# A change to a kernel

A Trainium2 kernel in raw Bass. Each change is traced through the code before it is run; then its result is given, and at the end why.

## The inputs

From the reference program:

~~~python
kernel_name = 'mk_hybrid_d1_jaxref_r8_fc9cd8'
~~~

The reference program's inputs, by name, type and shape:

~~~text
L0_attn_a_x: float32 [1, 1024, 256]
L0_attn_a_wq: float32 [2048, 256]
L0_attn_a_wk: float32 [512, 256]
L0_attn_a_wv: float32 [512, 256]
L0_attn_a_wo: float32 [256, 2048]
L0_attn_b_in_proj_w: float32 [1156, 256]
L0_attn_b_conv_w: float32 [640, 4]
L0_attn_b_conv_b: float32 [640]
L0_attn_b_dt_bias: float32 [4]
L0_attn_b_A_log: float32 [4]
L0_attn_b_D: float32 [4]
L0_attn_b_norm_w: float32 [512]
L0_attn_b_out_proj_w: float32 [256, 512]
L0_ffn_gate_w: float32 [8, 256]
L0_ffn_w_up: float32 [704, 256]
L0_ffn_w_gate: float32 [704, 256]
L0_ffn_w_down: float32 [256, 704]
L0_ffn_up_A: float32 [8, 16, 256]
L0_ffn_up_B: float32 [8, 704, 16]
L0_ffn_gate_A: float32 [8, 16, 256]
L0_ffn_gate_B: float32 [8, 704, 16]
L0_ffn_down_A: float32 [8, 16, 704]
L0_ffn_down_B: float32 [8, 256, 16]
~~~

## The kernel

This version passes the check below. Parts that the changes do not touch are left out, as marked.

~~~python
from contextlib import ExitStack
import numpy as np
import concourse.bass as bass
from concourse import mybir
F32 = mybir.dt.float32
F32R = mybir.dt.float32r
BF16 = mybir.dt.bfloat16
U16 = mybir.dt.uint16
U32 = mybir.dt.uint32
ALU = mybir.AluOpType
ACT = mybir.ActivationFunctionType
AX = mybir.AxisListType
P = 128
T = 1024
NT = T // P
# ... lines 16 to 19 left out
HI, LO = 0, 1
TERMS = ((HI, HI), (HI, LO), (LO, HI))
LN_EPS = 1e-5
MASKED = -1e30
HEADS, KV, HD = 16, 4, 128
GROUP = HEADS // KV
# ... lines 26 to 28 left out
NKEY = SINK + KWIN
# ... lines 30 to 38 left out
EXPERTS, RANK, HID = 8, 16, 704
# ... lines 40 to 42 left out
ALPHA = 2.0
SLOTS = 2
INNER, NH, STATE, CONV = 512, 4, 64, 4
CB = 6
INP_COLS = INNER + INNER + 2 * P
C_ID, C_AFTER, C_UPTO, C_ONES = (P * i for i in range(4))
B_ID, B_ECOL, B_M0 = 0, P, 2 * P
B_M1 = B_M0 + GROUP * P
B_MS = B_M1 + GROUP * NKEY
B_END = B_MS + NH * P
PR_CW, PR_CB, PR_NW, PR_D, PR_DTB, PR_AL, PR_GW = 0, 24, 30, 34, 38, 42, 46
# ... lines 54 to 65 left out
M_END = M_OUT + NH * D
M_CUTS = [0, 2 * KB * P, 6 * KB * P, M_OUT, M_END]
def build(nc, ins, out, phases=4):
    ctx = ExitStack()
    with ctx:
# ... lines 71 to 78 left out
        def at(name, shape, dt, offset):
            return nc.alloc_sbuf_tensor_at(name, shape, dt, offset=offset)
# ... lines 81 to 83 left out
        cb_bits = keep("const_bf16_bits", [P, B_END], U16)
        cb = cb_bits[:, :].bitcast(BF16)
# ... lines 86 to 98 left out
        A_W = -(-(A_K + KV * KTL * 4) // 32) * 32
        A_Q = A_W + 32768
# ... lines 101 to 104 left out
        assert END <= 229344, END
        ident = cf[:, C_ID:C_ID + P]
        identb = cb[:, B_ID:B_ID + P]
        ones = cf[:, C_ONES:C_ONES + P]
        PS = ctx.enter_context(nc.psum_tensor("psum", [P, 8, 512], F32))
        def bank(i):
            return PS[:, i, :]
# ... lines 112 to 120 left out
        def spread(ap, n):
            return ap.rearrange("p (a o) -> p a o", o=1).broadcast_to([ap.shape[0], ap.shape[1], n])
        def repeat(ap, n):
            return ap.rearrange("p (o a) -> p o a", o=1).broadcast_to([ap.shape[0], n, ap.shape[1]])
# ... lines 125 to 130 left out
        def layer_norm(x_ready, xt_free, banks, banks_free):
# ... lines 132 to 153 left out
            def norm_dve(e, h):
                xt_free(e, h)
                need(e, "rstd", h + 1)
                for t in range(HT * h, HT * h + HT):
                    e.tensor_scalar(xn(t), x[:, t, :], mv[:, t, 0:1], rstd[:, t:t + 1],
                                    ALU.subtract, ALU.mult).then_inc(LN["xn"], 1)
# ... lines 160 to 167 left out
            def hi_act(e, h):
                need(e, "tr", h + 1)
                for k in range(KB):
                    e.activation(xT[:, HI, k, HALF * h:HALF * h + HALF], bank(banks[h][k]),
                                 ACT.Copy).then_inc(LN["hi"], 1)
            def lo_dve(e, h):
                for k in range(KB):
                    need(e, "hi", 2 * h + k + 1)
                    seg = slice(HALF * h, HALF * h + HALF)
                    e.tensor_tensor(xT[:, LO, k, seg], bank(banks[h][k]), f32(xT[:, HI, k, seg]),
                                    ALU.subtract).then_inc(LN["lo"], 1)
# ... lines 179 to 188 left out
        def attention():
# ... lines 190 to 192 left out
            raw = at("w_raw", [P, 4, 1024], F32, A_W + 16384)
# ... lines 194 to 233 left out
            assert len(y_tile) == KV * NT
# ... lines 235 to 250 left out
            def sync(e):
                for n, name in enumerate(loads):
# ... lines 253 to 257 left out
                    e.dma_start(raw[:, n % 4, :], src).then_inc(s_raw[n % 4], 16)
            def w_hi(e, n):
                e.wait_ge(s_raw[n % 4], 16 * (n // 4 + 1))
                weight_free(e, n)
                e.activation(part(n, HI), raw[:, n % 4, :], ACT.Copy).then_inc(s_wh, 1)
            def w_lo(e, n):
                e.wait_ge(s_wh, n + 1)
                e.tensor_tensor(part(n, LO), raw[:, n % 4, :], f32(part(n, HI)), ALU.subtract).then_inc(s_wl, 1)
            def win(ap3, n):
                return bass.AP(ap3.tensor, ap3.offset + W0, [ap3.ap[0], (QT_LEN, n), (1, KWIN)])
            def gather(e, copy, which, k):
                src = xT[:, which, k, :]
                copy(xg_hl[:, which, k, :, SINK:NKEY], f32(win(src, NJ - 1)))
                return copy(xg_hl[:, which, k, :, 0:SINK], f32(repeat(xT[:, which, k, 0:SINK], NJ - 1)))
            def pe(e):
# ... lines 273 to 312 left out
                def scores(u):
# ... lines 314 to 322 left out
                    mask = cb[:, B_M0:B_M0 + GROUP * P] if j == 0 else cb[:, B_M1:B_M1 + GROUP * NKEY]
                    e.matmul(dst, identb[:, 0:qn], mask, start=True, stop=True)
                    for h in range(GROUP):
                        m = e.matmul(dst[:, h * nk:(h + 1) * nk], qT[:, h, Q0[j]:Q0[j] + qn],
                                     kT[:, g, KOFF[j]:KOFF[j] + nk], start=False, stop=True,
                                     skip_group_check=True)
# ... lines 329 to 378 left out
            def act(e):
                w_hi(e, 0)
                w_hi(e, 1)
                w_hi(e, 2)
# ... lines 383 to 386 left out
                for k in range(KB):
                    gather(e, lambda o, i: e.activation(o, i, ACT.Copy), HI, k).then_inc(s_xg, 1)
                def q_evac(n):
# ... lines 390 to 395 left out
                    e.activation(qT[:, h, HALF * half:HALF * half + HALF], bank(6), ACT.Copy,
                                 scale=float(HD) ** -0.5).then_inc(s_qt, 1)
                for j in range(NJ):
                    e.wait_ge(s_v, j + 1)
                    e.activation(v_hl[0:NK[j], HI, j, :], bank(4 + j % 2)[0:NK[j], :], ACT.Copy).then_inc(s_vhi, 1)
                    if j < 2 * GROUP:
                        q_evac(j)
                w_hi(e, 3)
                e.wait_ge(s_par, 16)
                e.wait_ge(s_cf, 16)
                e.activation(gw_hl[:, GW_PARTS:], cf[:, 0:GW_PAD - GW_PARTS], ACT.Copy, scale=0.0)
                e.activation(gw_hl[:, 0:GW_PARTS // 2], par[:, PR_GW:PR_END], ACT.Copy).then_inc(s_gwh, 1)
# ... lines 408 to 420 left out
                def pT_hi(u):
# ... lines 422 to 425 left out
                    e.activation(pT_hl[0:nk, u % 2, HI, 0:n], bank(2 + u % 2)[0:nk, 0:n], ACT.Copy).then_inc(s_phi, 1)
                def oT_hi(u):
# ... lines 428 to 431 left out
                    e.activation(oT_hl[:, HI, :, Q0[j]:Q0[j] + QN[j]],
                                 bank(4 + u % 2)[:, 0:GROUP * QN[j]].rearrange("p (h q) -> p h q", h=GROUP),
                                 ACT.Copy).then_inc(s_ohi, 1)
                for i in range(STEPS):
# ... lines 436 to 443 left out
                    if i in w_step:
                        w_hi(e, w_step[i])
                    if i == NU + 2:
                        early(phase, "hi0", e)
            def dve(e):
# ... lines 449 to 458 left out
                for k in range(KB):
                    gather(e, e.tensor_copy, LO, k).then_inc(s_xg, 1)
                for g in range(KV):
# ... lines 462 to 470 left out
                    e.tensor_copy(tiles[:, :, 0:SINK], repeat(keys[:, 0:SINK], NJ - 1)).then_inc(s_kev, 1)
                for j in range(NJ):
                    e.wait_ge(s_vhi, j + 1)
                    e.tensor_tensor(v_hl[0:NK[j], LO, j, :], bank(4 + j % 2)[0:NK[j], :],
                                    f32(v_hl[0:NK[j], HI, j, :]), ALU.subtract).then_inc(s_vlo, 1)
                e.wait_ge(s_gwh, 1)
                e.tensor_tensor(gw_hl[:, GW_PARTS // 2:GW_PARTS], par[:, PR_GW:PR_END], f32(gw_hl[:, 0:GW_PARTS // 2]),
                                ALU.subtract).then_inc(s_gwl, 1)
                def row_max(u):
# ... lines 480 to 484 left out
                    e.tensor_reduce(NEGM[0:qn, u % 4, :],
                                    bank(u % 2)[0:qn, 0:GROUP * nk].rearrange("p (h k) -> p h k", h=GROUP),
                                    AX.X, ALU.max, negate=True).then_inc(s_max, 1)
# ... lines 488 to 495 left out
                def pT_lo(u):
                    n, nk = GROUP * QN[units[u][1]], NK[units[u][1]]
                    e.wait_ge(s_phi, u + 1)
                    e.tensor_tensor(pT_hl[0:nk, u % 2, LO, 0:n], bank(2 + u % 2)[0:nk, 0:n],
                                    f32(pT_hl[0:nk, u % 2, HI, 0:n]), ALU.subtract).then_inc(s_plo, 1)
                def oT_lo(u):
# ... lines 502 to 504 left out
                    e.tensor_tensor(oT_hl[:, LO, :, seg],
                                    bank(4 + u % 2)[:, 0:GROUP * QN[j]].rearrange("p (h q) -> p h q", h=GROUP),
                                    f32(oT_hl[:, HI, :, seg]), ALU.subtract).then_inc(s_olo, 1)
# ... lines 508 to 512 left out
                for i in range(STEPS):
# ... lines 514 to 525 left out
                    for step, stage in ((NU, "veps0"), (NU + 1, "norm0"), (NU + 2, "lo0"), (NU + 3, "logits_copy0"),
                                        (NU + 4, "split0"), (NU + 4, "top0")):
                        if i == step:
                            early(phase, stage, e)
            def pool(e):
# ... lines 531 to 537 left out
                for i in range(NU + 1):
                    if i >= 1:
# ... lines 540 to 543 left out
                        e.tensor_tensor(p3, p3, spread(RDEN[0:qn, u % 4, :], nk), ALU.mult).then_inc(s_nrm, 1)
# ... lines 545 to 568 left out
        assert A_V + 2 * F_END * 4 <= A_W and A_W + F_END * 4 <= A_Q
        F_EVENTS = dict(lg=2, lgt=2, lgr=2, lgc=2, m8=NT, ix=NT, ixf=2, hot=4, mt=1, mtT=1, gm=1, dg=1, nm=1, nmc=1, ex=SLOTS, sum=1,
                        rs=1, wt=1, wb=4, wbc=4, u=4, uhi=4, ulo=4, mk=4, mk0=2, mk1=4, um_dve=4, um_pool=12,
                        dd0=4, dd=2, dh=2, dl=2, y=2, add=4)
        F_EVENTS |= {n: 2 * HB for n in "a b d sil0 sil1 t0 t1 ch0 ch1 mix mxh mxl".split()} | dict(chh=4 * HB, chl=4 * HB)
        FS = {n: sem(f"ffn_{n}") for n in F_EVENTS}
        def ffn(tag, first, before):
# ... lines 576 to 581 left out
            assert U_CH + 24576 <= 229344
# ... lines 583 to 617 left out
            def w_hi(e, n):
                e.wait_ge(s_fraw[n], 16)
                e.activation(w_hl[:, HI, piece(n)], f_raw[:, piece(n)], ACT.Copy).then_inc(s_fwh, 1)
            def w_lo(e, n):
                e.wait_ge(s_fwh, n + 1)
                e.tensor_tensor(w_hl[:, LO, piece(n)], f_raw[:, piece(n)], f32(w_hl[:, HI, piece(n)]),
                                ALU.subtract).then_inc(s_fwl_dve if n in F_LO_DVE else s_fwl_pool, 1)
# ... lines 625 to 651 left out
            def top(e, h):
# ... lines 653 to 662 left out
                if h:
                    e.tensor_reduce(MT, m8[:, :, 0:2].rearrange("p t k -> p k t"), AX.X, ALU.max).then_inc(FS["mt"], 1)
# ... lines 665 to 678 left out
            def masks(e, h):
                need(e, "ulo", 2 * h + 2)
                need(e, "hot", 2 * h + 2)
                for s in range(SLOTS):
                    for t in range(HT):
                        m = e.matmul(bank(4 + s)[:, t * P:(t + 1) * P], hot[:, s, HT * h + t, :], identb,
# ... lines 685 to 699 left out
            def base_lora(e, i):
# ... lines 701 to 705 left out
                for which in range(2):
                    m = three(e, bank(2 * which + i % 2), lambda w: blk(w, b, (FB_UPB, FB_GTB)[which]),
                              lambda w: um_hl[:, h, 0, which, w, :], False, True, skip_group_check=True)
                m.then_inc(FS["a"], 1)
            def pe(e):
                def second(i):
# ... lines 712 to 715 left out
                    for which in range(2):
                        m = three(e, bank(2 * which + i % 2), lambda w: blk(w, b, (FB_UPB, FB_GTB)[which]),
                                  lambda w: um_hl[:, h, 1, which, w, :], False, True, skip_group_check=True)
# ... lines 719 to 730 left out
                e.matmul(bank(7)[:, P:P + 2], ones[0:2, :], DG, start=True, stop=True).then_inc(FS["nm"], 1)
                lora_a(e, 1, (1,))
                need(e, "ex", SLOTS)
                e.matmul(bank(7)[:, P + 2:P + 4], ones, SUM, start=True, stop=True).then_inc(FS["sum"], 1)
                masks(e, 1)
                need(e, "wt", 1)
# ... lines 737 to 748 left out
                def down(i):
# ... lines 750 to 755 left out
                    for t in range(HT):
                        three(e, bank(4 + t // 2)[:, (t % 2) * D:(t % 2 + 1) * D],
                              lambda w: mix_hl[:, i % 2, w, t * P:(t + 1) * P],
                              lambda w: blk(w, b, FB_DN, D),
                              b == 0 and t % 2 == 0, False, skip_group_check=True)
# ... lines 761 to 764 left out
                def lora_down(h):
                    weights(e, [NPIECE - 1])
                    need(e, "dl", h + 1)
                    for t in range(HT):
                        m = three(e, bank(4 + t // 2)[:, (t % 2) * D:(t % 2 + 1) * D],
                                  lambda w: d_hl[:, w, t * P:(t + 1) * P], lambda w: w_hl[:, w, F_DB:F_DB + D],
                                  False, True, skip_group_check=True)
# ... lines 772 to 786 left out
            def act(e):
                def split(*pieces):
                    if first:
                        for n in pieces:
                            w_hi(e, n)
                def a_hi(h, parts=(0, 1)):
                    for which in parts:
                        need(e, "u", 2 * h + which + 1)
                        e.activation(us_hl[:, h, which, HI, :], bank(4 + which), ACT.Copy,
                                     scale=ALPHA).then_inc(FS["uhi"], 1)
                def mask0(h):
                    need(e, "mk", 2 * h + 1)
                    e.activation(mT[:, 0, half(h)], bank(4), ACT.Copy).then_inc(FS["mk0"], 1)
# ... lines 800 to 813 left out
                def silu(i, s):
                    need(e, "ab"[s], i + 1)
                    if i >= 1:
                        need(e, f"t{s}", i)
                    e.activation(sil[:, s, :], bank(i % 2), ACT.Silu).then_inc(FS[f"sil{s}"], 1)
# ... lines 819 to 822 left out
                for h in range(2):
                    silu(0, h)
                    for s in range(SLOTS):
                        need(e, "wb", 2 * h + s + 1)
                        e.activation(wb[:, s, half(h)], bank(wb_bank(h, s)), ACT.Copy).then_inc(FS["wbc"], 1)
                def hi_parts(i):
                    if i >= 2:
                        need(e, "d", i - 1)
                    for s in range(SLOTS):
                        need(e, f"ch{s}", i + 1)
                        e.activation(ch_hl[:, i % 2, s, HI, :], ch[:, i % 2, s, :], ACT.Copy).then_inc(FS["chh"], 1)
                    need(e, "mix", i + 1)
                    e.activation(mix_hl[:, i % 2, HI, :], mix[:, i % 2, :], ACT.Copy).then_inc(FS["mxh"], 1)
                def lora_hi(h):
# ... lines 837 to 839 left out
                    e.activation(d_hl[:, HI, :], dd[:, 2, :], ACT.Copy).then_inc(FS["dh"], 1)
                for i in range(N + 1):
                    if i == HB + 2:
                        lora_hi(0)
                    if 1 <= i < N:
                        silu(i, 0)
                    if i >= 2:
                        silu(i - 1, 1)
# ... lines 848 to 853 left out
            def dve(e):
# ... lines 855 to 858 left out
                def one_hot(h):
                    need(e, "ixf", h + 1)
                    seg = slice(HT * h, HT * h + HT)
                    for s in range(SLOTS):
                        e.tensor_tensor(hot[:, s, seg, :], repeat(cb[:, B_ECOL:B_ECOL + P], HT),
                                        spread(idxf[:, seg, s], P), ALU.is_equal).then_inc(FS["hot"], 1)
                def a_lo(h):
                    for which in range(2):
                        need(e, "uhi", 2 * h + which + 1)
                        e.scalar_tensor_tensor(out=us_hl[:, h, which, LO, :], in0=bank(4 + which), scalar=ALPHA,
                                               in1=f32(us_hl[:, h, which, HI, :]), op0=ALU.mult,
                                               op1=ALU.subtract).then_inc(FS["ulo"], 1)
                def mask1(h):
# ... lines 872 to 874 left out
                    e.tensor_tensor(mT[:, 2, half(h)], bank(5), mT[:, 0, half(h)], ALU.subtract).then_inc(FS["mk1"], 1)
                def gated(i, s):
# ... lines 877 to 879 left out
                    e.tensor_tensor(tt[:, s, :], bank(2 + i % 2), sil[:, s, :], ALU.mult).then_inc(FS[f"t{s}"], 1)
# ... lines 881 to 889 left out
                for which in range(2):
                    for w in (HI, LO):
                        e.tensor_tensor(um_hl[:, 0, 0, which, w, :], f32(us_hl[:, 0, which, w, :]),
                                        mT[:, 0, half(0)], ALU.mult).then_inc(FS["um_dve"], 1)
                top(e, 1)
                need(e, "mtT", 1)
                e.tensor_reduce(GM, bank(7)[0:2, 0:P], AX.X, ALU.max, negate=True).then_inc(FS["gm"], 1)
                need(e, "gm", 1)
                e.tensor_scalar(DG, ident[0:2, 0:2], GM, None, ALU.mult).then_inc(FS["dg"], 1)
# ... lines 899 to 905 left out
                e.tensor_tensor(WT, EX, spread(RS, NT), ALU.mult).then_inc(FS["wt"], 1)
# ... lines 907 to 910 left out
                def slot(i, s):
# ... lines 912 to 920 left out
                    e.tensor_tensor(ch[:, i % 2, s, :], tt[:, s, :], wb[:, s, half(h)], ALU.mult).then_inc(FS[f"ch{s}"], 1)
                def lo_parts(i):
                    for s in range(SLOTS):
                        need(e, "chh", 2 * i + s + 1)
                        e.tensor_tensor(ch_hl[:, i % 2, s, LO, :], ch[:, i % 2, s, :], f32(ch_hl[:, i % 2, s, HI, :]),
                                        ALU.subtract).then_inc(FS["chl"], 1)
                    need(e, "mxh", i + 1)
                    e.tensor_tensor(mix_hl[:, i % 2, LO, :], mix[:, i % 2, :], f32(mix_hl[:, i % 2, HI, :]),
                                    ALU.subtract).then_inc(FS["mxl"], 1)
                def lora_mask(h):
# ... lines 931 to 934 left out
                    for s in range(SLOTS):
                        e.scalar_tensor_tensor(out=dd[:, s, :], in0=bank(6 + s), scalar=ALPHA, in1=mT[:, s, half(h)],
                                               op0=ALU.mult, op1=ALU.mult).then_inc(FS["dd0"], 1)
# ... lines 938 to 940 left out
                    e.tensor_tensor(d_hl[:, LO, :], dd[:, 2, :], f32(d_hl[:, HI, :]), ALU.subtract).then_inc(FS["dl"], 1)
# ... lines 942 to 966 left out
            def pool(e):
# ... lines 968 to 971 left out
                def masked(h, s):
                    for which in range(2):
                        for w in (HI, LO):
                            e.tensor_tensor(um_hl[:, h, s, which, w, :], f32(us_hl[:, h, which, w, :]),
                                            mT[:, (0, 2)[s], half(h)], ALU.mult).then_inc(FS["um_pool"], 1)
# ... lines 977 to 1000 left out
            phase.update(early_stages(ln))
            phase.update(sync=sync, pe=pe, act=act, dve=dve, pool=pool, split0=split0,
                         logits0=lambda e: logits(e, 0), logits_copy0=lambda e: logits_copy(e, 0),
                         logits_tr0=lambda e: logits_tr(e, 0), top0=lambda e: top(e, 0),
                         lora_a0=lambda e: lora_a(e, 0), base_x0=lambda e: base_x(e, 0),
                         x_ready=lambda e, t: need(e, "add", t // 2 + 1),
                         xt_free=lambda e, h: need(e, "a", HB * (h + 1)),
                         free=lambda e: need(e, "add", 4),
                         banks_free=lambda e: need(e, "t1", N - 1),
                         um0_done=lambda e: need(e, "b", HB), loop_done=lambda e: need(e, "d", N))
            return phase
        def mixer(before):
            wm_hl = at("ssd_w_hl", [P, 2, M_END], F32R, A_W)
            w0_hl = at("ssd_w0_hl", [P, 2, M_CUTS[1]], F32R, A_Q + 47104)
            m_raw = at("ssd_w_raw", [P, M_END], F32, A_Q)
            GAP = A_V + 2 * F_END * 4
            XR = T + CONV - 1
            xr = [at(f"conv_in{n}", [P, XR], F32, o) for n, o in enumerate((GAP, A_Q + 4 * M_END))]
            sd = at("ssd_small", [P, 13 * 32], F32, GAP + 4128)
            assert GAP + 4128 + 13 * 128 <= A_W
            Z0 = A_Q + 4 * M_END + 4128
            zs = at("silu_z", [P, NH, T], F32, Z0)
            xs = at("xs", [P, NH, T], F32, Z0 + 16384)
            xsD = at("xs_D", [P, NH, T], F32, Z0 + 32768)
# ... lines 1025 to 1046 stand in the diff
                            lambda e, h: before["banks_free"](e) if h == 0 else before["free"](e))
# ... lines 1048 to 1053 stand in the diff
            after_copy = {}
            for n in range(2 * NB):
                former = [m for m in range(n) if IN_BANK[m] == IN_BANK[n]]
                after_copy[n] = former[-1] + 1 if former else 0
            PIECE_OF = [0, 0, 1, 1, 1, 1, 2, 2, 2, 2]
            def piece(n):
                return slice(M_CUTS[n], M_CUTS[n + 1])
            def w_part(n, which):
                return w0_hl[:, which, :] if n == 0 else wm_hl[:, which, piece(n)]
            def w_hi(e, n):
                e.wait_ge(S["raw"], 16 * 4)
                e.activation(w_part(n, HI), m_raw[:, piece(n)], ACT.Copy).then_inc(S["wh"], 1)
            def w_lo(e, n):
                e.wait_ge(S["wh"], n + 1)
                e.tensor_tensor(w_part(n, LO), m_raw[:, piece(n)], f32(w_part(n, HI)),
                                ALU.subtract).then_inc(S[f"wl{n}"], 1)
            def in_proj(e, n):
                b, h = order[n]
                w_of = w0_hl if b < 2 else wm_hl
                e.wait_ge(S[f"wl{PIECE_OF[b]}"], 1)
                e.wait_ge(S["ipx"], after_copy[n])
                for k in range(KB):
                    o = M_IN + (b * KB + k) * P
                    m = three(e, bank(IN_BANK[n]), lambda w: w_of[:, w, o:o + P], lambda w: xT[:, w, k, half(h)],
                              k == 0, k == KB - 1)
                m.then_inc(S["ip"], 1)
            def in_proj0(e):
                ln["ready"](e, 0)
                for n in range(2):
                    in_proj(e, n)
            def half(h):
                return slice(HALF * h, HALF * h + HALF)
            def tile(c):
                return slice(P * c, P * c + P)
            def sync(e):
                before["um0_done"](e)
                for n in range(4):
                    e.dma_start(m_raw[:, piece(n)], ins["ssd"][:, piece(n)]).then_inc(S["raw"], 16)
            def pe(e):
                ln["tr"](e, 1)
                ln["ready"](e, 1)
                in_proj(e, 2)
                in_proj(e, 3)
                before["free"](e)
                e.wait_ge(S["ipx"], 3)
                for t in range(NT):
                    m = e.transpose(bank(7)[:, t * NH:(t + 1) * NH],
                                    xr[1][0:NH, CONV - 1 + t * P:CONV - 1 + (t + 1) * P], ident[0:NH, 0:NH])
                m.then_inc(S["dt"], 1)
                for n in range(4, 2 * NB):
# ... lines 1104 to 1121 stand in the diff
                        m = e.transpose(bank(3)[:, tile(h)], xs[:, h, tile(c)], ident)
                    m.then_inc(S["xt"], 1)
                def outputs(c):
                    e.wait_ge(S["ce"], c + 1)
                    if c:
                        e.wait_ge(S["st"], c)
                        e.wait_ge(S["y"], c)
                    else:
                        e.wait_ge(S["X"], 1)
                    for h in range(NH):
                        m = e.matmul(bank(4)[:, tile(h)], xd[c % 2][:, h, :], wt[c % 2][:, h, :], start=True, stop=c == 0)
                        if c:
                            m = e.matmul(bank(4)[:, tile(h)], st[c % 2][0:STATE, h, :], ce[c % 2][0:STATE, h, :],
                                         start=False, stop=True)
                    m.then_inc(S["Y"], 1)
                    if c < NT - 1:
                        e.wait_ge(S["xdd"], c + 1)
                        e.wait_ge(S["bt"], c + 1)
                        e.matmul(bank(5)[0:STATE, :], btok[:, c % 2, :], xdd[c % 2].rearrange("p h l -> p (h l)"),
                                 start=True, stop=True).then_inc(S["St"], 1)
                def project(c):
                    if c == 0:
                        e.wait_ge(S["wl3"], 1)
                    if c >= 2:
                        e.wait_ge(S["fin"], c - 1)
                    if c == 1:
                        e.wait_ge(S["dt_dve"], 1)
                    e.wait_ge(S["g2"], c + 1)
                    for h in range(NH):
                        m = e.matmul(bank(6 + c % 2)[:, D:D + 1], g2[c % 2][:, h, :], ones[:, 0:1], start=h == 0,
                                     stop=h == NH - 1)
                    m.then_inc(S["ss"], 1)
                    e.wait_ge(S["glo"], c + 1)
                    for h in range(NH):
                        o = M_OUT + h * D
                        m = three(e, bank(6 + c % 2)[:, 0:D], lambda w: (g_hi, g_lo)[w][:, h, :],
                                  lambda w: wm_hl[:, w, o:o + D], h == 0, h == NH - 1)
                    m.then_inc(S["O"], 1)
                for i in range(NT + 2):
                    if i < NT:
                        decays(i)
                    if 1 <= i <= NT:
                        outputs(i - 1)
                    if i == NT:
                        early(phase, "tr0", e)
                    if i == NT + 1:
                        for stage in ("logits0", "lora_a0", "logits_tr0", "base_x0"):
                            early(phase, stage, e)
                    if i >= 2:
                        project(i - 2)
# ... lines 1172 to 1177 stand in the diff
                    b, h = order[n]
                    e.wait_ge(S["ip"], n + 1)
                    if h == 0 and b >= 2:
                        if b == 3:
                            e.wait_ge(S["dt"], 1)
                        else:
                            e.wait_ge(S["cv"], CONV * (CONVS.index(b - 2) + 1))
                    e.activation(xr[b % 2][:, CONV - 1 + HALF * h:CONV - 1 + HALF * h + HALF], bank(IN_BANK[n]),
                                 ACT.Copy).then_inc(S["ipx"], 1)
                def silu_z(n):
                    b, h = order[n]
                    e.wait_ge(S["ip"], n + 1)
                    e.wait_ge(S["sl"], 2)
                    e.activation(zs[:, b - CB, half(h)], bank(IN_BANK[n]), ACT.Silu).then_inc(S["ipx"], 1)
                def silu(b):
                    e.wait_ge(S["cv"], CONV * (CONVS.index(b) + 1))
                    if b == 0:
                        for n, rows in enumerate((slice(STATE, P), slice(0, STATE))):
                            e.activation(bcT[0:STATE, n, :], cb_pre[rows, :], ACT.Silu).then_inc(S["sl"], 1)
                        return
                    e.activation(dst(b), dst(b), ACT.Silu).then_inc(S["sl"], 1)
                    e.wait_ge(S["sl"], b + 1)
                    e.activation(xsD[:, b - 2, :], dst(b), ACT.Copy,
                                 scale=par[:, PR_D + b - 2:PR_D + b - 1]).then_inc(S["xd"], 1)
                for n in range(4):
                    conv_in(n)
                e.activation(AN, par[:, PR_AL:PR_AL + NH], ACT.Exp).then_inc(S["dt_act"], 1)
                e.wait_ge(S["dt_dve"], 2)
                e.activation(E1, AV, ACT.Exp, scale=-1.0).then_inc(S["dt_act"], 1)
                for n in range(4, 8):
                    conv_in(n)
# ... lines 1209 to 1225 stand in the diff
                        e.wait_ge(S["de"], c + 1)
                        if c >= 2:
                            e.wait_ge(S["xdd"], c - 1)
                            e.wait_ge(S["ce"], c - 1)
                            e.wait_ge(S["st1"], c - 2)
                        e.activation(Lm[c % 2].rearrange("p h l -> p (h l)"), bank(0), ACT.Exp).then_inc(S["L"], 1)
                        e.activation(ecs[c % 2][0:STATE].rearrange("p h l -> p (h l)"), bank(1)[0:STATE, :],
                                     ACT.Exp).then_inc(S["L"], 1)
                        e.wait_ge(S["G"], c + 1)
# ... lines 1235 to 1240 stand in the diff
                        c = i - 1
                        e.wait_ge(S["g"], c + 1)
# ... lines 1243 to 1248 stand in the diff
                w_lo(e, 1)
                ln["norm"](e, 1)
                ln["lo"](e, 1)
                e.wait_ge(S["raw"], 16 * 4)
                for h in range(NH):
                    o = M_OUT + h * D
                    e.tensor_scalar(m_raw[:, o:o + D], m_raw[:, o:o + D], par[:, PR_NW + h:PR_NW + h + 1], None,
                                    ALU.mult).then_inc(S["nw"], 1)
                w_lo(e, 2)
                def conv(b):
                    k0 = CONV * CONVS.index(b)
                    tap = lambda k: par[:, PR_CW + CONV * b + k:PR_CW + CONV * b + k + 1]
                    e.wait_ge(S["ipx"], order.index((b, 1)) + 1)
                    e.tensor_scalar(dst(b), xr[b % 2][:, CONV - 1:XR], tap(CONV - 1),
                                    par[:, PR_CB + b:PR_CB + b + 1], ALU.mult, ALU.add).then_inc(S["cv"], 1)
                    for k in range(CONV - 1):
                        e.wait_ge(S["cv"], k0 + k + 1)
                        e.scalar_tensor_tensor(out=dst(b), in0=xr[b % 2][:, k:k + T], scalar=tap(k), in1=dst(b),
                                               op0=ALU.mult, op1=ALU.add).then_inc(S["cv"], 1)
                e.wait_ge(S["pad"], 1)
                t3 = lambda a: a.rearrange("p (t h) -> p t h", h=NH)
                done = [0]
                def step(i):
                    i.then_inc(S["dt_dve"], 1)
                    done[0] += 1
                    e.wait_ge(S["dt_dve"], done[0])
                e.wait_ge(S["dt"], 1)
                step(e.tensor_tensor(t3(V), t3(bank(7)[:, 0:NT * NH]), repeat(par[:, PR_DTB:PR_DTB + NH], NT), ALU.add))
                step(e.scalar_tensor_tensor(out=AV, in0=V, scalar=-1.0, in1=V, op0=ALU.mult, op1=ALU.max))
                step(e.tensor_scalar(RL, V, 0.0, None, ALU.max))
                conv(0)
                e.wait_ge(S["dt_act"], 2)
                step(e.tensor_scalar(U1, E1, 1.0, None, ALU.add))
                step(e.tensor_scalar(D1, U1, -1.0, None, ALU.add))
                step(e.tensor_scalar(Z1, D1, 0.0, None, ALU.is_equal))
                step(e.tensor_tensor(N1, D1, Z1, ALU.add))
                step(e.reciprocal(R1, N1))
                step(e.tensor_tensor(SP, R1, E1, ALU.mult))
                step(e.tensor_scalar(AN, AN, -1.0, None, ALU.mult))
                conv(2)
                e.wait_ge(S["dt_act"], 3)
                step(e.tensor_tensor(N1, L1, Z1, ALU.add))
# ... lines 1291 to 1296 stand in the diff
                    if c == 0:
                        e.wait_ge(S["ip"], 2 * NB)
                        for n in range(4):
# ... lines 1300 to 1306 stand in the diff
                    if i == NT:
                        early(phase, "norm0", e)
                    c = i
# ... lines 1310 to 1321 stand in the diff
                        e.tensor_tensor(ce[c % 2][0:STATE], ecs[c % 2][0:STATE], repeat(bcT[0:STATE, 1, tile(c)], NH),
                                        ALU.mult).then_inc(S["ce"], 1)
                    if 1 <= i <= NT:
                        c = i - 1
                        new = st[(c + 1) % 2][0:STATE]
                        if c < NT - 1:
                            if c:
                                e.tensor_tensor(st_t[0:STATE], st[c % 2][0:STATE],
                                                ecs[c % 2][0:STATE, :, P - 1:P].broadcast_to([STATE, NH, P]),
                                                ALU.mult).then_inc(S["st1"], 1)
                                e.wait_ge(S["st1"], c)
                            e.wait_ge(S["St"], c + 1)
                            add = bank(5)[0:STATE, :].rearrange("p (h l) -> p h l", h=NH)
                            if c:
                                e.wait_ge(S["Y"], c)
                                e.tensor_tensor(new, add, st_t[0:STATE], ALU.add).then_inc(S["st"], 1)
                            else:
                                e.tensor_copy(new, add).then_inc(S["st"], 1)
                        e.wait_ge(S["Y"], c + 1)
                        if c >= 2:
                            e.wait_ge(S["glo"], c - 1)
                            e.wait_ge(S["g2"], c - 1)
                        e.wait_ge(S["xd"], NH)
                        e.tensor_tensor(gy[c % 2], bank(4).rearrange("p (h l) -> p h l", h=NH), xsD[:, :, tile(c)],
# ... lines 1346 to 1348 left out
                        e.wait_ge(S["ghi"], c + 1)
                        e.tensor_tensor(g_lo, gy[c % 2], f32(g_hi), ALU.subtract).then_inc(S["glo"], 1)
                    if i >= 3:
                        c = i - 3
                        e.wait_ge(S["ri"], c + 1)
                        e.scalar_tensor_tensor(out=x[:, c, :], in0=bank(6 + c % 2)[:, 0:D], scalar=RI[:, c:c + 1],
                                               in1=x[:, c, :], op0=ALU.mult, op1=ALU.add).then_inc(S["fin"], 1)
                        early(phase, "stats", e, c)
                        if c == HT - 1:
                            early(phase, "veps0", e)
                    if 2 <= i < NT + 2:
                        c = i - 2
                        e.wait_ge(S["O"], c + 1)
                        e.tensor_scalar(VE[:, c:c + 1], bank(6 + c % 2)[:, D:D + 1], 1.0 / INNER, 1e-5, ALU.mult,
                                        ALU.add).then_inc(S["ve"], 1)
                    if i == NT:
                        early(phase, "logits_copy0", e)
                    if i == NT + 1:
                        early(phase, "top0", e)
            def pool(e):
                before["free"](e)
                for n in range(2):
                    i = e.memset(xr[n][:, 0:CONV - 1], 0.0)
# ... lines 1372 to 1378 stand in the diff
                    if c < NT - 1:
                        e.wait_ge(S["X"], c + 1)
                        e.wait_ge(S["L"], 2 * c + 2)
                        if c >= 2:
                            e.wait_ge(S["St"], c - 1)
                        e.tensor_tensor(xdd[c % 2], xd[c % 2], Lm[c % 2][:, :, P - 1:P].broadcast_to([P, NH, P]),
                                        ALU.mult).then_inc(S["xdd"], 1)
                    if 1 <= i <= NT:
# ... lines 1387 to 1396 stand in the diff
                        e.tensor_tensor(RI[:, c:c + 1], VE[:, c:c + 1], minus_half[:, 0:1], ALU.pow).then_inc(S["ri"], 1)
            def banks_free(e):
                e.wait_ge(S["L"], 2 * NT)
                e.wait_ge(S["st"], NT - 1)
            def banks_free2(e):
                e.wait_ge(S["wt"], NT)
                e.wait_ge(S["bt"], NT)
                e.wait_ge(S["y"], NT)
            phase.update(early_stages(ln))
            phase.update(w_hi0=lambda e: w_hi(e, 0), w_lo0=lambda e: w_lo(e, 0), in_proj0=in_proj0)
            phase.update(sync=sync, pe=pe, act=act, dve=dve, pool=pool, spare=5, banks_free=banks_free,
                         banks_free2=banks_free2, us_free=lambda e: e.wait_ge(S["y"], NT),
                         x_ready=lambda e, t: e.wait_ge(S["fin"], t + 1),
                         xt_free=lambda e, h: e.wait_ge(S["ip"], 2 * NB),
                         free=lambda e: e.wait_ge(S["fin"], NT))
            return phase
        att = attention()
        chain = [att]
        if phases >= 2:
            chain.append(ffn("f0", True, chain[-1]))
        if phases >= 3:
            chain.append(mixer(chain[-1]))
        if phases >= 4:
# ... lines 1420 to 1424 left out
        def _(e):
# ... lines 1426 to 1430 left out
            e.dma_start(cb_bits[:, :], ins["cb"]).then_inc(s_cb, 16)
# ... lines 1432 to 1463 left out
def constants():
    r, c = np.arange(P)[:, None], np.arange(P)[None, :]
    cf = np.concatenate([r == c, r > c, r <= c, np.ones((P, P))], 1)
# ... lines 1467 to 1472 left out
    cb = np.concatenate([r == c, np.broadcast_to(c // RANK, (P, P)), drop(m0, GROUP), drop(m1, GROUP), drop(ms, NH)], 1)
    bits = cb.astype(np.float32).view(np.uint32) >> 16
    return cf.astype(np.float32), bits.astype(np.uint16)
def pack(i):
# ... lines 1477 to 1492 left out
    ip = a["attn_b_in_proj_w"]
    z, xbc, dt = ip[:INNER], ip[INNER:2 * INNER + 2 * STATE], ip[2 * INNER + 2 * STATE:]
    B, C = slice(INNER, INNER + STATE), slice(INNER + STATE, INNER + 2 * STATE)
# ... lines 1496 to 1499 left out
    par = [cw.reshape(CB, P, CONV).transpose(1, 0, 2), cbias.reshape(CB, P).T,
           a["attn_b_norm_w"].reshape(NH, P).T, row(a["attn_b_D"]), row(a["attn_b_dt_bias"]), row(a["attn_b_A_log"]),
           kmaj(a["ffn_gate_w"])]
    cf, cb = constants()
    return {
        "x": a["attn_a_x"].reshape(T, D), "cf": cf, "cb": cb,
# ... lines 1506 to 1523 left out
~~~

## The check

Each version is built for the chip and then run in the instruction-level simulator with its race detector on. The run must end, and the outputs must be finite and agree with the reference within bounds. A version can fail by a data race, a semaphore race, a deadlock, NaN or inf, wrong values, a read of memory that it has not written, or a refusal by the build. The simulator fills memory that was never written with NaN and refuses most reads of bytes that still belong to an earlier tile.

## Change 1, to the kernel above

~~~diff
--- before.py
+++ after.py
@@ -1025,22 +1025,25 @@
             bcT = at("bcT", [P, 2, T], F32, Z0 + 49152)
             assert Z0 + 57344 <= 229344
             V, AV, E1, U1, L1, D1, Z1, N1, R1, SP, DT, AA, RL = (sd[:, 32 * i:32 * i + 32] for i in range(13))
+            AAH, AAL = V, AV
             AN, VE, RI = sm[:, 0:4], sm[:, 8:16], sm[:, 16:24]
             slots = ([A_W + 2048 * i for i in range(5)] + [A_W + 4 * M_END + 2048 * i for i in range(5)]
                      + [A_Q + 2048 * i for i in range(9)] + [A_W + 8 * M_END + 2048 * i for i in range(2)]
                      + [GAP, GAP + 2048])
             def pair(name, dt=F32):
                 return [at(f"{name}{n}", [P, NH, P], dt, slots.pop(0))[:, :, :] for n in range(2)]
-            ar, Lm, ecs, xd, xdd, wt = (pair(n) for n in ("ar", "decay", "expcs", "x_dt", "x_dt_decay", "w_mix"))
+            ar_hi, Lm, ecs, xd, xdd, wt = (pair(n, F32R if n == "ar_hi" else F32) for n in ("ar_hi", "decay", "expcs", "x_dt", "x_dt_decay", "w_mix"))
             ce, st, gy, g2 = (pair(n) for n in ("c_exp", "state", "gated", "gated_sq"))
             st_t = at("state_decayed", [P, NH, P], F32, slots.pop(0))[:, :, :]
             g_hi, g_lo = (at(n, [P, NH, P], F32R, slots.pop(0))[:, :, :] for n in ("g_hi", "g_lo"))
             btok = at("b_tok", [P, 2, STATE], F32, Z0 + 57344)
-            assert Z0 + 58368 <= 229344 and not slots
+            ar_lo = at("ar_lo", [P, NH, P], F32R, Z0 + 57856)[:, :, :]
+            after_r, ones_r = (at(n, [P, P], F32R, Z0 + o)[:, :] for n, o in (("after_r", 59904), ("ones_r", 60416)))
+            assert Z0 + 60928 <= 229344 and not slots
             CONVS = [0] + list(range(2, CB))
             dst = lambda b: cb_pre[:, :] if b == 0 else xs[:, b - 2, :]
             cb_pre = at("conv_cb", [P, T], F32, Z0 + 4096 * (NH - 1))
-            names = ("raw wh wl0 wl1 wl2 wl3 nw pad ip ipx cv sl xd dt dt_dve dt_act ar de L G xt X xdd wt ce Y St st1 st y g ghi glo g2 ss "
+            names = ("arl cst raw wh wl0 wl1 wl2 wl3 nw pad ip ipx cv sl xd dt dt_dve dt_act ar de L G xt X xdd wt ce Y St st1 st y g ghi glo g2 ss "
                      "ve ri O fin bt").split()
             S = {n: sem(f"ssd_{n}") for n in names}
             ln = layer_norm(before["x_ready"], before["xt_free"], ((0, 2), (1, 3)),
@@ -1048,6 +1051,7 @@
             phase = {"next": {}}
             upto = cf[:, C_UPTO:C_UPTO + P]
             after = cf[:, C_AFTER:C_AFTER + P]
+            DT_DONE = 16
             NB = CB + NH
             order = [(0, 0), (1, 0), (1, 1), (0, 1)] + [(b, h) for b in (2, 3, 6, 4, 7, 5, 8, 9) for h in range(2)]
             IN_BANK = [0, 2, 1, 3] + [4 + n % 3 for n in range(4, 2 * NB)]
@@ -1104,18 +1108,23 @@
                     in_proj(e, n)
                 def decays(c):
                     e.wait_ge(S["ar"], c + 1)
+                    e.wait_ge(S["arl"], c + 1)
                     if c == 0:
                         e.wait_ge(S["ipx"], 4)
+                        e.wait_ge(S["cst"], 1)
                         e.wait_ge(S["sl"], CB)
                     else:
                         e.wait_ge(S["L"], 2 * c)
                         e.wait_ge(S["wt"], c)
                         e.wait_ge(S["bt"], c)
                         e.wait_ge(S["X"], c)
-                    rhs = ar[c % 2].rearrange("p h l -> p (h l)")
-                    e.matmul(bank(0), identb, cb[:, B_MS:B_END], start=True, stop=False)
-                    e.matmul(bank(0), after, rhs, start=False, stop=True)
-                    e.matmul(bank(1)[0:STATE, :], ones[:, 0:STATE], rhs, start=True, stop=True).then_inc(S["de"], 1)
+                    rhs = [a.rearrange("p h l -> p (h l)") for a in (ar_hi[c % 2], ar_lo)]
+                    e.matmul(bank(0), identb, cb[:, B_MS:B_END], start=True, stop=True)
+                    for w in (HI, LO):
+                        e.matmul(bank(0), after_r, rhs[w], start=False, stop=True, skip_group_check=True)
+                    for w in (HI, LO):
+                        m = e.matmul(bank(1), ones_r, rhs[w], start=w == HI, stop=w == LO)
+                    m.then_inc(S["de"], 1)
                     e.matmul(bank(2)[:, 0:P], bcT[0:STATE, 0, tile(c)], bcT[0:STATE, 1, tile(c)], start=True, stop=True)
                     e.transpose(bank(2)[:, P:P + STATE], bcT[0:STATE, 0, tile(c)], ident[0:STATE, 0:STATE]).then_inc(S["G"], 1)
                     for h in range(NH):
@@ -1172,6 +1181,8 @@
             def act(e):
                 before["loop_done"](e)
                 w_hi(e, 1)
+                e.activation(after_r, after, ACT.Copy)
+                e.activation(ones_r, ones, ACT.Copy).then_inc(S["cst"], 1)
                 ln["hi"](e, 1)
                 w_hi(e, 2)
                 def conv_in(n):
@@ -1209,17 +1220,17 @@
                 e.wait_ge(S["dt_dve"], 4)
                 e.activation(L1, U1, ACT.Ln).then_inc(S["dt_act"], 1)
                 silu(0)
-                e.wait_ge(S["nw"], NH)
-                w_hi(e, 3)
-                silu(2)
                 for n in range(8, 2 * NB, 2):
                     b = order[n][0]
                     take = silu_z if b >= CB else conv_in
                     take(n)
                     take(n + 1)
                     if b < CB:
-                        silu(b - 1)
-                silu(CB - 1)
+                        silu(b - 2)
+                e.wait_ge(S["nw"], NH)
+                w_hi(e, 3)
+                for b in (CB - 2, CB - 1):
+                    silu(b)
                 for i in range(NT + 1):
                     c = i
                     if c < NT:
@@ -1235,6 +1246,15 @@
                         if c >= 2:
                             e.wait_ge(S["St"], c - 1)
                         e.activation(btok[:, c % 2, :], bank(2)[:, P:P + STATE], ACT.Copy).then_inc(S["bt"], 1)
+                        e.wait_ge(S["xt"], c + 1)
+                        if c >= 2:
+                            e.wait_ge(S["Y"], c - 1)
+                        if c == 0:
+                            e.wait_ge(S["dt_dve"], DT_DONE)
+                        for h in range(NH):
+                            m = e.activation(xd[c % 2][:, h, :], bank(3)[:, tile(h)], ACT.Copy,
+                                             scale=DT[:, c * NH + h:c * NH + h + 1])
+                        m.then_inc(S["X"], 1)
                     if i == NT:
                         early(phase, "hi0", e)
                     if i >= 1:
@@ -1243,6 +1263,9 @@
                         if c:
                             e.wait_ge(S["O"], c)
                         e.activation(g_hi, gy[c % 2], ACT.Copy).then_inc(S["ghi"], 1)
+                        if c >= 2:
+                            e.wait_ge(S["ss"], c - 1)
+                        e.activation(g2[c % 2], gy[c % 2], ACT.Square).then_inc(S["g2"], 1)
             def dve(e):
                 ln["stats"](e, *range(HT, NT))
                 ln["veps"](e, 1)
@@ -1291,6 +1314,8 @@
                 step(e.tensor_tensor(SP, N1, SP, ALU.mult))
                 step(e.tensor_tensor(DT, SP, RL, ALU.add))
                 step(e.tensor_tensor(t3(AA), t3(DT), repeat(AN, NT), ALU.mult))
+                step(e.tensor_copy(AAH.bitcast(F32R), AA))
+                step(e.tensor_tensor(AAL, AA, AAH, ALU.subtract))
                 for b in range(3, CB):
                     conv(b)
                 def make_ar(c):
@@ -1300,7 +1325,7 @@
                             e.wait_ge(S[f"wl{n}"], 1)
                     if c >= 2:
                         e.wait_ge(S["de"], c - 1)
-                    e.tensor_tensor(ar[c % 2], repeat(upto, NH), spread(AA[:, c * NH:(c + 1) * NH], P),
+                    e.tensor_tensor(ar_hi[c % 2], repeat(upto, NH), spread(AAH[:, c * NH:(c + 1) * NH], P),
                                     ALU.mult).then_inc(S["ar"], 1)
                 make_ar(0)
                 for i in range(NT + 3):
@@ -1310,12 +1335,8 @@
                     if c + 1 < NT:
                         make_ar(c + 1)
                     if c < NT:
-                        e.wait_ge(S["xt"], c + 1)
                         if c >= 2:
                             e.wait_ge(S["Y"], c - 1)
-                            e.wait_ge(S["xdd"], c - 1)
-                        e.tensor_tensor(xd[c % 2], bank(3).rearrange("p (h l) -> p h l", h=NH),
-                                        spread(DT[:, c * NH:(c + 1) * NH], P), ALU.mult).then_inc(S["X"], 1)
                         e.wait_ge(S["L"], 2 * c + 2)
                         e.wait_ge(S["bt"], c + 1)
                         e.tensor_tensor(wt[c % 2], repeat(bank(2)[:, 0:P], NH), Lm[c % 2], ALU.mult).then_inc(S["wt"], 1)
@@ -1372,7 +1393,17 @@
                 i.then_inc(S["pad"], 1)
                 ln["rstd"](e, 1)
                 w_lo(e, 3)
+                def make_ar_lo(c):
+                    if c == 0:
+                        e.wait_ge(S["dt_dve"], DT_DONE)
+                    else:
+                        e.wait_ge(S["de"], c)
+                    e.tensor_tensor(ar_lo, repeat(upto, NH), spread(AAL[:, c * NH:(c + 1) * NH], P),
+                                    ALU.mult).then_inc(S["arl"], 1)
+                make_ar_lo(0)
                 for i in range(NT + 2):
+                    if i + 1 < NT:
+                        make_ar_lo(i + 1)
                     if i == NT:
                         early(phase, "rstd0", e)
                     c = i
@@ -1387,10 +1418,6 @@
                         c = i - 1
                         e.wait_ge(S["y"], c + 1)
                         e.tensor_tensor(gy[c % 2], gy[c % 2], zs[:, :, tile(c)], ALU.mult).then_inc(S["g"], 1)
-                        e.wait_ge(S["g"], c + 1)
-                        if c >= 2:
-                            e.wait_ge(S["ss"], c - 1)
-                        e.tensor_tensor(g2[c % 2], gy[c % 2], gy[c % 2], ALU.mult).then_inc(S["g2"], 1)
                     if i >= 2:
                         c = i - 2
                         e.wait_ge(S["ve"], c + 1)
~~~

### Trace

1. The diff in order.
 - Names: AAH and AAL alias V and AV. The `ar` pair becomes `ar_hi` in F32R. New buffers are `ar_lo` at Z0+57856, `after_r` at Z0+59904 and `ones_r` at Z0+60416, with the limit raised to Z0+60928. Semaphores `arl` and `cst` are added, and DT_DONE = 16.
 - PE `decays`: two added waits, F32R hi/lo matmuls into bank 0, and bank 1 written on all 128 partitions.
 - ACT: the constants are copied, `w_hi(3)` moves after the in-projection copies, and the `silu` calls are shifted. `xd` (bank 3, DT) and `g2` now run here.
 - DVE: two more `step`s, `make_ar` uses AAH, and the `xd` block goes with its xt and xdd waits.
 - Pool: `make_ar_lo` added, the `g2` multiply removed.

2. Does DT_DONE match? The steps are V, AV, RL = 3; U1, D1, Z1, N1, R1, SP, AN = 10; N1 = 11, SP = 12, DT = 13, AA = 14, AAH = 15, AAL = 16. ACT's earlier `wait_ge(S["dt_dve"], 2)` and `4` still mean AV and U1. The count holds.

3. Are the aliases free? V is last read by RL at step 3. AV is read by ACT for E1, and DVE passed `wait_ge(S["dt_act"], 2)` before U1. AAL reads AAH after `step` waited for 15, which covers the same-engine hazard the Trainium skill gives for VectorE without a semaphore. Closed.

4. Buffer layout. btok is 2*64*4 = 512 bytes, from 57344 to 57856. ar_lo is 2048, up to 59904, and the two constants are 512 each, up to 60928. They are disjoint. Slot list: 5+5+9+2+2 = 23; ten pairs plus st_t, g_hi and g_lo = 23, so `not slots` holds. With D = 256, M_END = 3584 and Z0 = A_Q + 18464, the new end is A_Q + 79392. A_K lies in left-out lines, so the sum against 229344 cannot be formed. The growth of the limit is 2560 bytes.

5. Could `after_r` and `ones_r` land on live data of the previous phase? ACT writes them after `before["loop_done"](e)`, that is d ≥ N, so all base down-projections have finished. The ch, ch_hl and mix buffers are done by then. d_hl may still be read by `lora_down(1)`; its address is in left-out lines. ACT's `lora_hi` writes precede this in its queue. No printed line shows an overlap, and this stays as a risk. `ar_lo` is written only after dt_dve ≥ 16, and Pool has passed `before["free"]`.

6. Matmul operands. `after_r` and `ones_r` are F32R written by ACT Copy; `ar_hi` is written by DVE and `ar_lo` by Pool, both with F32R outputs. Stationary [128,128] and moving [128,512] fill one bank. Bank 0: the mask matmul has start=True, then two have start=False with skip_group_check, so the bits set by the first make both add. Bank 1: start on HI, stop on LO. Values: 0/1 times hi plus 0/1 times lo restores AA closely, since AAL = AA − AAH. Only bank(1)[0:STATE] is read, and `ipx ≥ 4` protects the whole of bank 1 from the in-projection use. Fine.

7. cst: `after_r` has no increment and `ones_r` has one. The Trainium skill describes ScalarE's queue as strict FIFO. Is the first copy finished when the second increments? Both are on one in-order engine, `after_r` being issued earlier, and the printed `gw_hl` pair publishes two ACT writes with one increment too. PE waits cst ≥ 1 at c = 0. cf was awaited by ACT through `s_cf` in attention. Long work follows before decays(0), since sl ≥ 6 is also awaited and those increments come later on ACT.

8. ACT's new order. `order` indices: b=2 at 4,5; 3 at 6,7; 6 at 8,9; 4 at 10,11; 7 at 12,13; 5 at 14,15; 8 and 9 last.
 - silu(0) makes sl = 2, so silu_z(8) passes.
 - n=10: conv_in(10) waits cv ≥ 8 (conv 2 done), then silu(2) makes sl = 3, and its wait is b+1 = 3.
 - n=14: cv ≥ 12 needs conv(3), which comes after DVE's AA, AAH and AAL; these need dt_act 3, already issued. Then silu(3) makes sl = 4.
 - n=16 and n=18 are silu_z. zs[3] overwrites cb_pre, whose reads ended at sl = 2.
 - After the loop: nw ≥ 4, w_hi(3), silu(4) on cv 16, silu(5) on cv 20. conv(5) needs ipx ≥ 16, which has been issued.
 No cycle. xr reuse keeps its cv waits.

9. Does the late w_hi(3) block anyone? Pool's w_lo(3) waits wh ≥ 4. make_ar(0) on DVE waits wl3 and ip 20, after all convs, so ACT's silus are not held up. m_raw piece 3 occupies A_Q+10240 to 14336, the st[1] and gy[0] slots; both are written by DVE after wl3. Closed.

10. ar_lo has one buffer. make_ar_lo(0) needs dt_dve 16 and gives arl = 1. At i=0, make_ar_lo(1) waits de ≥ 1; de is carried by the last bank 1 matmul of decays(0), which is the last read of ar_lo. At i=6, make_ar_lo(7) waits de ≥ 7. At i=7 nothing is issued. PE's arl ≥ c+1 can be met only by the right increment.

11. Does Pool waiting de ≥ i+1 at the head of trip i close a cycle? Trip i=4 needs decays(4), which needs L ≥ 8, wt ≥ 4, bt ≥ 4, X ≥ 4 and ar ≥ 5. These come from ACT and DVE trip 3. ACT trip 3 needs xdd ≥ 2, ce ≥ 2, St ≥ 2 and Y ≥ 2; its trip 2 tail needs g ≥ 2 (Pool trip 2) and O ≥ 1. PE before decays(4) runs outputs(2), which needs xdd ≥ 3 (Pool trip 2) and y ≥ 2, and project(1), which needs g2 ≥ 2 (ACT trip 2). All lie in Pool trips below 4. Trip 1: de ≥ 2 needs X ≥ 1, wt ≥ 1 and L ≥ 2, all from trip 0. No cycle.

12. xd on ACT. Removed with the block: xt, and xdd ≥ c−1. ACT has xt ≥ c+1 and Y ≥ c−1, and it waited `xdd ≥ c-1` before writing Lm in the same trip. Pool's read of xd(c−2) is therefore done. DVE keeps Y ≥ c−1 for wt. Bank 3 is rewritten only after PE's X ≥ c. DT scalar columns are [P,1] F32, ordered by dt_dve ≥ 16. xd's memory was wm_hl's in-projection part, and xt ≥ 1 follows PE's last in_proj. The transpose layout h*128+l matches tile(h).

13. g2 on ACT. It reads gy after g ≥ c+1, and its slot is free by ss ≥ c−1. DVE's overwrite of gy waits g2 ≥ c−1 and glo ≥ c−1. g2[0] covers part of xr[1], whose last reader conv(5) finished before silu(5) passed cv 20. Square gives the same product.

14. Weighing. No printed line yields a fault. The riskiest new access is Pool's write of the single `ar_lo`, closed by `e.wait_ge(S["de"], c)`. Left over are the unseen space total and the unseen tail buffers beside `after_r`. The forecast is a pass.

Verdict before the run: it passes the check (chance of passing: 77 in 100).

### Result

The version failed with a data race.

~~~text
RaceCondition: Single-core race (core 0)
READ(x_dt1_108) without proper synchronization with prior op WRITE(x_dt1_108) which is Activation instruction #521, but this READ is only synchronized with Activation instructions through #520.
Prior Instruction I-5034 : ACT Activation wait:S[ssd_Y]>=6 out=[dt.float32@x_dt1_108_set:[[512, 128], [1, 128]]] in=[dt.float32@psum_set+1536:[[4096, 128], [1, 128]], 0, dt.float32@ssd_small_96_set+348:[[416, 128], [1, 1]], 0] func=ActivationFunctionType.Copy 
Current Instruction I-3128 :  PE Matmult wait:S[ssd_y]>=7 out=[dt.float32@psum_set+2048:[[4096, 128], [1, 128]]] in=[dt.float32@w_mix1_112_set:[[512, 128], [1, 128]], dt.float32@x_dt1_108_set:[[512, 128], [1, 128]]] start_tensor_calc=True stop_tensor_calc=False tile_size=(128, 128) tile_position=(0, 0) 
~~~

## Trying a fix

The message sets the PE read of `x_dt1`, the `outputs` matmul with `ssd_y>=7`, so c = 7, against ACT instruction #521. Scale offset 348 = 320 + 4*7 makes #521 the h = 0 write of `xd` for c = 7. Change 1 moved this write from DVE to ACT, but `outputs` waits `X` only at c = 0. On DVE, `xd` preceded `ce`, so `ce >= c + 1` covered it. For c = 1 to 6, `decays(c + 1)` still waits `X >= c + 1` first; at c = 7 no further `decays` runs. `ce >= 8` reaches ACT only through `bt >= 8`, raised just before #521. The repair must supply `X >= c + 1` in `outputs`. Waiting there also puts bank 3's last read before `Y`, hence before the `y` wait in `banks_free2`.

~~~diff
--- before.py
+++ after.py
@@ -1136,6 +1136,5 @@
                         e.wait_ge(S["st"], c)
                         e.wait_ge(S["y"], c)
-                    else:
-                        e.wait_ge(S["X"], 1)
+                    e.wait_ge(S["X"], c + 1)
                     for h in range(NH):
                         m = e.matmul(bank(4)[:, tile(h)], xd[c % 2][:, h, :], wt[c % 2][:, h, :], start=True, stop=c == 0)
~~~

`X` rises once per trip, on the last of four in-order ACT copies, so `X >= 8` covers all of `xd` for c = 7. No cycle appears: that ACT block needs `xt >= 8` and `Y >= 6`, both raised by PE before `outputs(7)`. A later `X` increment follows the counted ones on ACT. The remaining risk is a second fault hidden so far, in the next phase's reuse of buffers or in left-out lines; a pass is the more likely outcome. Chance of passing: 86 in 100.

The patched version passed the check.

The run confirms that an unconditional `e.wait_ge(S["X"], c + 1)` removes the reported race and that no second fault shows in the check; the patched version was not run on a chip. The patch cures the fault and keeps all of change 1. For c = 0 to 6 PE already had this wait, so it adds an order at c = 7 alone, and that order is needed. The try's "only through `bt >= 8`" is too narrow: DVE also has `e.wait_ge(S["L"], 2 * c + 2)`, raised earlier on ACT. The other printed reader of `xd`, Pool's `xdd` multiply, already waits `X >= c + 1`. The increment of `y`, on which the try's remark about `banks_free2` rests, is not printed.

## Why change 1 failed

The rule comes from the code and the Trainium skill's overview: engines order each other only through semaphores. Before the change, DVE's single in-order queue tied `xd` to the later `ce`, so one wait served for both; once ACT writes `xd`, its reader needs a wait that reaches that ACT write, directly or through another engine. A chip is exposed too: PE could read chunk 5's values left in `xd[1]`. How often is not run.

The trace in hindsight. Step 12 went wrong. It paired the removed DVE block with its own waits ("Removed with the block: xt, and xdd ≥ c−1") and checked what ACT must wait for before writing `xd`. It never took the PE reader, `e.matmul(bank(4)[:, tile(h)], xd[c % 2][:, h, :], ...)`, and asked which wait proves the new ACT write complete.

Running PE by hand at i = 8 would have shown the gap. Step 11 quoted `X ≥ 4` for `decays(4)` but stopped at a middle trip, and did not note that this wait was also the protection of `outputs(3)`. Step 14's "No printed line yields a fault" is false. It named `ar_lo` as the riskiest new access; that one is closed, and the moved `xd` write was the open one.

To carry over. When a write moves to another engine, recheck every reader and later writer that was ordered, directly or through another engine, by a later instruction of the old engine. Run the last trip too, where a guard such as `if i < NT` can drop the only wait that still covered the read.
